# A change to a kernel

A Trainium2 kernel in raw Bass. Each change is traced through the code before it is run; then its result is given, and at the end why.

## The inputs

From the reference program:

~~~python
kernel_name = 'mk_macaron_d2_jaxref_r8_3435a4'
~~~

The reference program's inputs, by name, type and shape:

~~~text
L0_attn_x: float32 [16, 256, 128]
L0_attn_wq: float32 [128, 1024]
L0_attn_wk_down: float32 [128, 64]
L0_attn_wv_down: float32 [128, 64]
L0_attn_wk_up: float32 [32, 128]
L0_attn_wv_up: float32 [32, 128]
L0_attn_wo: float32 [1024, 128]
L0_ffn_router_w: float32 [8, 128]
L0_ffn_expert_fc: float32 [8, 128, 512]
L0_ffn_expert_proj: float32 [8, 128, 512]
L1_attn_Wq: float32 [128, 128]
L1_attn_Wk: float32 [128, 32]
L1_attn_Wv: float32 [128, 32]
L1_attn_Wo: float32 [128, 128]
L1_ffn_router_w: float32 [32, 128]
L1_ffn_router_bias: float32 [32]
L1_ffn_gate_w: float32 [32, 128, 128]
L1_ffn_up_w: float32 [32, 128, 128]
L1_ffn_down_w: float32 [32, 128, 128]
L1_ffn_sgate_w: float32 [512, 128]
L1_ffn_sup_w: float32 [512, 128]
L1_ffn_sdown_w: float32 [128, 512]
~~~

## The kernel

This version passes the check below. Parts that the changes do not touch are left out, as marked.

~~~python
import numpy as np
import concourse.bass as bass
from concourse import mybir
from contextlib import ExitStack
F32, F16, BF16, I32, U32 = (mybir.dt.float32, mybir.dt.float16, mybir.dt.bfloat16, mybir.dt.int32,
                            mybir.dt.uint32)
ALU = mybir.AluOpType
ACT = mybir.ActivationFunctionType
AX = mybir.AxisListType
P = 128
D = 128
TOKENS = 4096
NT = TOKENS // P
# ... lines 14 to 17 left out
SX, SW, SP = 2.0 ** 8, 2.0 ** 8, 2.0 ** 10
# ... lines 19 to 39 left out
HEADS, KV, LAT = 8, 2, 32
# ... lines 41 to 46 left out
        self.sem, self.base = sem, 0
    def at(self, n):
        return self.sem, n + self.base
def stepped(eng, first, last, body, unroll=4):
# ... lines 51 to 63 left out
def wait(eng, signal, n):
    if not is_static(n) or n > 0:
        eng.wait_ge(*signal.at(n))
def build(nc, a, out, phases=None):
    phases = phases or PHASES
    ctx = ExitStack()
    with ctx:
        def sb(name, shape, dt):
            return ctx.enter_context(nc.sbuf_tensor(name, shape, dt))
        def signal(name):
            return Signal(ctx.enter_context(nc.semaphore(name)))
        X = sb("X", [P, NT * D], F32)
# ... lines 76 to 87 left out
        IDH = sb("IDH", [P, P], F16)
        IDF = sb("IDF", [P, P], F32)
# ... lines 90 to 112 left out
        def area(shape, dt, start=None):
            if start is not None:
                area_at[0] = start
            n = int(np.prod(shape))
            words = n if dt == F32 else -(-n // 2)
            v = AREA[:, area_at[0]:area_at[0] + words]
            area_at[0] += words
            assert area_at[0] <= AREA_WORDS
            v = v if dt == F32 else v.bitcast(dt)
            if len(shape) == 2:
                v = v.rearrange("p (a b) -> p a b", b=shape[1])
            if len(shape) == 3:
                v = v.rearrange("p (a b c) -> p a b c", b=shape[1], c=shape[2])
            return v
# ... lines 127 to 145 left out
        QS = area([3, 2048], F16, 0)
# ... lines 147 to 156 left out
        LNSP0 = area([1], F32)
        PB0 = [area([2, 1536], F16) for _ in range(2)]
        MT = area([2, 256], F16)
        MX0 = area([2, 8], F32)
        RC0 = area([8], F32)
        OHL = [area([256], F16) for _ in range(2)]
        OTB0 = area([512], F16)
        KS = XNH.rearrange("p (b v k) -> p b v k", v=KV, k=256)
        WST0 = PF[:, :, :].rearrange("p a b -> p (a b)")
        WQT, WOH, WKS, WVS, WUK, WUV = (WST0[:, c:c + n] for c, n in (
# ... lines 167 to 173 stand in the diff
        RF = area([2, 160], F32)
# ... lines 175 to 191 stand in the diff
            return PS[:, b:b + n, :].rearrange("p b c -> p (b c)")
        query_rows = nc.dram_tensor("query_rows", [2, 2, P, KV * 256], F16, kind="Internal").ap()
        for L in (L0, L1):
            L.xs = [nc.dram_tensor(f"slots_{L.tag}_{q}", [L.part_blocks * P, D], F32, kind="Internal").ap()
                    for q in range(L.parts)]
            L.ys = [nc.dram_tensor(f"results_{L.tag}_{q}", [L.part_blocks * P, D], F32, kind="Internal").ap()
                    for q in range(L.parts)]
        x_loaded, bias_loaded = signal("x_loaded"), signal("bias_loaded")
        staged = [signal(f"weights_staged{u}") for u in range(3)]
        w_hi, w_lo, w_down = signal("weights_hi"), signal("weights_lo"), signal("weights_down")
        zeros, filled = signal("zeros_ready"), {L.tag: signal("slots_zeroed_" + L.tag) for L in (L0, L1)}
# ... lines 203 to 232 left out
        def product3(psum, lhs, rhs, start=True, stop=True, **kw):
            nc.tensor.matmul(psum, lhs[0], rhs[0], start=start, stop=False, **kw)
            nc.tensor.matmul(psum, lhs[0], rhs[1], start=False, stop=False, **kw)
            return nc.tensor.matmul(psum, lhs[1], rhs[0], start=False, stop=stop, **kw)
        def setup_sync(sp):
            sp.dma_start(X[:, :].rearrange("p (t d) -> p t d", d=D),
                         a["x"].rearrange("(t p) d -> p t d", p=P)).then_inc(x_loaded.sem, 16)
            sp.dma_start(BIAS[:, :], a["bias"]).then_inc(bias_loaded.sem, 16)
            for n, (src, hi, lo, m) in enumerate(splits):
# ... lines 242 to 244 left out
                if n == 2:
# ... lines 246 to 248 left out
                    for dst, name in ((PJ[:, :], "pj"), (WGU[:, 0, :], "wg"), (WGU[:, 1, :], "wu"), (WD[:, :], "wd"),
                                      (SD[:, :], "sd")):
                        sp.dma_start(dst, a[name]).then_inc(w_down.sem, 16)
# ... lines 252 to 258 left out
        def setup_pool(pool):
            nc.gpsimd.memset(IDF[:, :], 0.0).then_inc(cst_step.sem, 1)
# ... lines 261 to 272 left out
            nc.gpsimd.tensor_copy(IDH[:, :], IDF[:, :]).then_inc(consts.sem, 1)
        def split_scalar(act, first, last):
            for n, (src, hi, lo, m) in list(enumerate(splits))[first:last]:
                act.wait_ge(*staged[n % 3].at(16 * (n // 3 + 1)))
                nc.scalar.activation(hi, STG[:, n % 3, :m], ACT.Copy, scale=SW).then_inc(w_hi.sem, 1)
        def split_vector(dve, first, last):
            for n, (src, hi, lo, m) in list(enumerate(splits))[first:last]:
                dve.wait_ge(*w_hi.at(n + 1))
                nc.vector.scalar_tensor_tensor(out=lo, in0=STG[:, n % 3, :m], scalar=SW, in1=hi,
                                               op0=ALU.mult, op1=ALU.subtract).then_inc(w_lo.sem, 1)
        class Chain:
            def __init__(self, eng, sig, n=0):
                self.eng, self.sig, self.n = eng, sig, n
            def __call__(self, ins):
                self.n += 1
                ins.then_inc(self.sig.sem, 1)
                self.eng.wait_ge(*self.sig.at(self.n))
        def statistics(tile):
            return nc.vector.bn_stats(STAT[:, bass.ds(tile, 1), :].rearrange("p a b -> p (a b)"),
                                      X[:, bass.ds(tile * D, D)]).then_inc(ln_stat.sem, 1)
# ... lines 293 to 323 left out
        def ln_transpose(pe, g, at=0):
# ... lines 325 to 330 left out
        def ln_half(act, g, at=0):
# ... lines 332 to 334 left out
        def ln_rest(dve, g, at=0):
            dve.wait_ge(*ln_hi.at(g + 1))
            nc.vector.tensor_tensor(XT[:, g * 2 * GC + GC:(g + 1) * 2 * GC], banks(at + g % 2),
                                    XT[:, g * 2 * GC:g * 2 * GC + GC], ALU.subtract).then_inc(ln_xt.sem, 1)
# ... lines 339 to 346 left out
        def ln_vector(dve, first, link):
# ... lines 348 to 352 left out
            dve.wait_ge(*ln_stat.at(NT))
# ... lines 354 to 372 left out
        def route_tensor(pe, L):
            for q in range(L.parts):
# ... lines 375 to 382 left out
                nc.tensor.transpose(banks(5)[0:1, 0:P], BEX[:, :], IDF[:, :]).then_inc(rt_brow.sem, 1)
# ... lines 384 to 391 left out
        def route_part(dve, L, q, link):
# ... lines 393 to 413 left out
            if L is L1:
                nc.vector.tensor_tensor(ex, lg, M8[:, tq, 0:1].to_broadcast([P, TQ, E]),
                                        ALU.subtract).then_inc(rt_shift.sem, 1)
                nc.vector.tensor_tensor(W4[:, tq, :], M8[:, tq, 0:4], M8[:, tq, 0:1].to_broadcast([P, TQ, 4]),
                                        ALU.subtract).then_inc(rt_shift.sem, 1)
# ... lines 419 to 424 left out
            else:
                link(nc.vector.tensor_tensor(SLOT[:, :ET], OH[0][:, :ET], OH[1][:, :ET], ALU.add))
                link(nc.vector.tensor_tensor(PICK[:, :ET], OH[2][:, :ET], OH[3][:, :ET], ALU.add))
                nc.vector.tensor_tensor(MH[:, :ET], SLOT[:, :ET], PICK[:, :ET], ALU.add).then_inc(rt_choice.sem, 1)
# ... lines 429 to 485 left out
        def route_scalar(act, L):
            if L is L1:
                ex = EX[:, :L.ET]
                for q in range(L.parts):
                    for n, v in enumerate((ex, W4[:, q * L.tiles:(q + 1) * L.tiles, :])):
                        act.wait_ge(*rt_shift.at(2 * q + n + 1))
                        nc.scalar.activation(v, v, ACT.Exp).then_inc(rt_exp.sem, 1)
# ... lines 493 to 512 left out
        def shared_tensor(pe, half, k=None):
# ... lines 514 to 562 left out
        def shared_scalar(act, half, k=None):
            def columns(g):
                wait(act, sh_t, g + 1)
                wait(act, sh_y, g)
                nc.scalar.activation(turned_rows, banks(4), ACT.Copy).then_inc(sh_tc.sem, 1)
            def group(g):
                for j in range(SC):
# ... lines 570 to 574 left out
                    nc.scalar.activation(HA[:, (j % 2) * GC:(j % 2 + 1) * GC], banks(j % 2), ACT.Silu,
                                         scale=1.0 / (SX * SW)).then_inc(sh_silu.sem, 1)
# ... lines 577 to 592 left out
        def shared_add(dve, g):
            dve.wait_ge(*sh_y.at(g + 1))
            x = X[:, bass.ds(g * GC, GC)]
            nc.vector.scalar_tensor_tensor(out=x, in0=banks(7), scalar=L1.YC, in1=x,
                                           op0=ALU.mult, op1=ALU.add).then_inc(sh_add.sem, 1)
        def shared_group_vector(dve, g):
            for j in range(SC):
# ... lines 600 to 602 left out
                nc.vector.scalar_tensor_tensor(out=HS[:, g % 2, j * GC:(j + 1) * GC], in0=banks(2 + j % 2),
                                               scalar=1.0 / (SX * SW), in1=HA[:, (j % 2) * GC:(j % 2 + 1) * GC],
                                               op0=ALU.mult, op1=ALU.mult).then_inc(sh_h.sem, 1)
# ... lines 606 to 785 left out
        def top4_scalar(act):
            L = L1
            def result(s, u):
# ... lines 789 to 791 left out
                nc.scalar.activation(YS[:, u % 2, :], banks(6 + u % 2), ACT.Copy).then_inc(bl_y.sem, 1)
                store_result(act, L, s, u, s // L.part_steps if is_static(s) else part[0])
            part = [0]
            def x_copy(s, u):
# ... lines 796 to 798 left out
                nc.scalar.activation(XTF[:, u % 2, :], banks(u % 2), ACT.Copy).then_inc(bl_xt.sem, 1)
# ... lines 800 to 821 left out
        def top4_step_vector(dve, s, u):
# ... lines 823 to 832 left out
            nc.vector.scalar_tensor_tensor(out=HF[:, v, :4 * P].rearrange("p (j h) -> p j h", h=P), in0=got,
                                           scalar=1.0 / SX, in1=HA[:, :4 * P].rearrange("p (j h) -> p j h", h=P),
                                           op0=ALU.mult, op1=ALU.mult).then_inc(bl_h.sem, 1)
# ... lines 836 to 839 left out
        def blocks_scalar(act, L):
            HCOL, XCOL, YCOL = L.J * L.HC * P, L.J * P, L.J * D
            def x_hi(s, u):
# ... lines 843 to 845 left out
                nc.scalar.activation(XTB[:, u % 2, :XCOL], banks(u % 2)[:, :XCOL], ACT.Copy).then_inc(bl_xhi.sem, 1)
# ... lines 847 to 870 left out
        def blocks_vector(dve, L, last):
            HCOL, XCOL = L.J * L.HC * P, L.J * P
            def xt(s, u):
                dve.wait_ge(*bl_xhi.at(s + 1))
                nc.vector.tensor_tensor(XTB[:, u % 2, XCOL:2 * XCOL], banks(u % 2)[:, :XCOL], XTB[:, u % 2, :XCOL],
                                        ALU.subtract).then_inc(bl_xt.sem, 1)
            def step(s, u):
# ... lines 878 to 886 left out
                nc.vector.scalar_tensor_tensor(out=HF[:, v, :HCOL], in0=banks(2 + 2 * v, 2), scalar=1.0 / (SX * SW),
                                               in1=HA[:, :HCOL], op0=ALU.mult, op1=ALU.mult).then_inc(bl_h.sem, 1)
# ... lines 889 to 979 left out
        def write_groups(sp, L):
            for g in range(NG):
                sp.wait_ge(*cb_add[L.slot[g]].at(L.turn[g] + 1))
                t = slice(g * GT, (g + 1) * GT)
                sp.dma_start(out.rearrange("(t p) d -> p t d", p=P)[:, t, :],
                             X[:, g * GC:(g + 1) * GC].rearrange("p (t d) -> p t d", d=D)).then_inc(written.sem, 16)
        def combine_vector(dve, L, k, link, nxt):
            last = not k
# ... lines 988 to 1036 left out
        def combine_scalar(act, k, nxt):
            ln_base(k)
            for g in range(0, NG, 2):
                for n in (g, g + 1):
                    ln_half(act, n)
                if nxt == "attn0":
                    attn0_head(act, g // 2, attn0_weights_scalar, q_hi, k_hi, v_hi)
        def combine_tensor(pe, k, L, nxt):
            ln_base(k)
            for g in range(0, NG, 2):
                for n in (g, g + 1):
                    ln_transpose(pe, n)
                if L:
                    for n in (g, g + 1):
                        ln_logits(pe, L, n)
                if nxt == "attn0":
# ... lines 1053 to 1068 stand in the diff
             "weights", "constants", "weight_products", "weights_hi", "weights_lo", "k_products", "k_hi", "k_lo",
             "v_products", "v_hi", "v_lo", "q_products", "q_hi", "q_lo", "scores_upper", "max_upper",
             "scores_lower", "max_lower", "max_transposed", "max_copied", "scores_by_key", "exp",
             "p_hi", "p_lo", "values", "sums_inverted", "values_normed", "values_hi", "values_lo",
             "values_transposed", "values_t_copied", "projected", "added"))
        a_qw = [signal(f"attn0_q_written{u}") for u in range(2)]
        a_qr = [signal(f"attn0_q_read{u}") for u in range(3)]
        a_mr = [signal(f"attn0_max_row{u}") for u in range(2)]
        SCALE0 = float(P) ** -0.5 / (SX * SX)
        def exists(u):
            return 0 <= u < UNITS
        def q_batch(t, back):
            b, odd = divmod(t + 6 - back, 2)
# ... lines 1082 to 1089 left out
        def attn0_weights_sync(sp):
            for dst, name in ((WQT, "wqT"), (WOH, "woh"), (WKS, "wkd"), (WVS, "wvd"), (WUK, "wkuT"), (WUV, "wvuP")):
                sp.dma_start(dst, a[name]).then_inc(a_w.sem, 16)
# ... lines 1093 to 1104 left out
        def attn0_weights_scalar(act):
            act.wait_ge(*a_prod.at(1))
            for w, src in attn0_weights():
                nc.scalar.activation(w[0], src, ACT.Copy, scale=SW).then_inc(a_whi.sem, 1)
        def attn0_weights_vector(dve):
            for n, (w, src) in enumerate(attn0_weights()):
                dve.wait_ge(*a_whi.at(n + 1))
                nc.vector.scalar_tensor_tensor(out=w[1], in0=src, scalar=SW, in1=w[0], op0=ALU.mult,
                                               op1=ALU.subtract).then_inc(a_wlo.sem, 1)
        def attn0_sync(sp):
# ... lines 1115 to 1120 left out
            def q_read(b):
# ... lines 1122 to 1124 left out
                for n, h in enumerate((0, 0, 1)):
                    src = query_rows[b % 2, h].rearrange("(r l) (v q) -> l v r q", l=LAT, v=KV)
                    dst = QS[n * LAT:(n + 1) * LAT, (b + 1) % 3, :].rearrange("l (v r q) -> l v r q", v=KV, r=4)
                    sp.dma_start(dst, src).then_inc(a_qr[b % 3].sem, 16)
# ... lines 1129 to 1144 left out
        def attn0_pool(pool):
            nc.gpsimd.memset(VP0.rearrange("p t (v c) -> p (t v) c", c=65)[:, :, LAT], 1.0).then_inc(a_cst.sem, 1)
            nc.gpsimd.memset(LNSP0, LOGSP).then_inc(a_cst.sem, 1)
            nc.gpsimd.tensor_copy(IDB[:, :], IDF[:, :]).then_inc(a_cst.sem, 1)
# ... lines 1149 to 1156 left out
            for half in range(2):
                pool.wait_ge(*ln_xt.at((half + 1) * NG // 2))
                nc.gpsimd.memset(XNH[96:97, half * NT * D:(half + 1) * NT * D], MSCALE).then_inc(a_cst.sem, 1)
                pool.wait_ge(*a_cst.at(7 + half))
# ... lines 1161 to 1189 left out
        def q_hi(act, b):
            act.wait_ge(*a_q.at(b + 1))
            wait(act, a_qw[b % 2], 16 * (b // 2))
            nc.scalar.activation(QHL[:, b % 2, 0:512], banks(7), ACT.Copy, scale=1.0 / SW).then_inc(a_qhi.sem, 1)
        def k_hi(act, b):
            act.wait_ge(*a_k.at(b + 1))
            nc.scalar.activation(KS[0:96, b, :, :].rearrange("p v k -> p (v k)"), banks(K_BANKS[b % 4])[0:96, :],
                                 ACT.Copy, scale=1.0 / SW).then_inc(a_khi.sem, 1)
        def v_hi(act, n):
            act.wait_ge(*a_v.at(n + 1))
            v = VP0[:, n * 8:(n + 1) * 8, :].rearrange("p t (v c) -> p (t v) c", c=65)
            nc.scalar.activation(v[:, :, 0:LAT], banks(5).rearrange("p (t c) -> p t c", c=LAT), ACT.Copy,
                                 scale=1.0 / SW).then_inc(a_vhi.sem, 1)
# ... lines 1203 to 1208 left out
        def k_lo(dve, b):
            dve.wait_ge(*a_khi.at(b + 1))
            k = KS[32:64, b, :, :].rearrange("p v k -> p (v k)")
            nc.vector.scalar_tensor_tensor(out=k, in0=banks(K_BANKS[b % 4])[32:64, :], scalar=1.0 / SW, in1=k,
                                           op0=ALU.mult, op1=ALU.subtract).then_inc(a_klo.sem, 1)
        def v_lo(dve, n):
# ... lines 1215 to 1232 left out
        def attn0_tensor(pe):
# ... lines 1234 to 1278 left out
            def values(u):
                b, kv = divmod(u, 2)
                wait(pe, a_plo, u + 1)
                wait(pe, a_olo, u)
                for q in range(2):
                    for r in range(4):
                        o = (q * 4 + r) * 33
                        for k in range(q + 1):
                            at = 1024 + r * P if k else r * 256 + q * P
                            p = [PB0[n][:, u % 2, at:at + P] for n in range(2)]
                            v = VP0[:, 2 * b + k, kv * 65:(kv + 1) * 65]
                            nc.tensor.matmul(banks(5)[:, o:o + 33], p[0], v[:, 0:33], start=k == 0, stop=False)
                            nc.tensor.matmul(banks(5)[:, o:o + 32], p[0], v[:, 33:65], start=False, stop=False)
                            ins = nc.tensor.matmul(banks(5)[:, o:o + 33], p[1], v[:, 0:33], start=False, stop=k == q)
                ins.then_inc(a_pv.sem, 1)
            def values_turned(u):
                wait(pe, a_olo, u + 1)
                wait(pe, a_mc, min(u + 5, UNITS))
                for n in range(2):
                    for q in range(2):
                        at = (n * 2 + q) * P
                        ins = nc.tensor.transpose(banks(6).bitcast(F16)[:, at:at + P], OHL[n][:, q * P:(q + 1) * P],
                                                  IDH[:, :])
                ins.then_inc(a_ot.sem, 1)
# ... lines 1303 to 1336 left out
        def attn0_scalar(act):
            def values_hi(u):
# ... lines 1339 to 1348 left out
            def exp(u):
# ... lines 1350 to 1353 left out
            def p_hi(u):
                act.wait_ge(*a_ex.at(u + 1))
                wait(act, a_pv, u - 1)
                nc.scalar.activation(PB0[0][:, u % 2, :], PF[:, u % 2, :], ACT.Copy).then_inc(a_phi.sem, 1)
# ... lines 1358 to 1367 left out
        def attn0_vector(dve, last):
            def max_upper(u):
                dve.wait_ge(*a_s.at(u + 1))
                wait(dve, a_mt, u - 1)
                nc.vector.reduce_max(MX0[:, u % 2, 4:8], PS[:, 0:2, :].rearrange("p b (r k) -> p (b r) k", k=256),
                                     axis=AX.X).then_inc(a_max.sem, 1)
# ... lines 1374 to 1377 left out
            def norm(u):
                dve.wait_ge(*a_pv.at(u + 1))
                o = banks(5)[:, 0:264].rearrange("p (h c) -> p h c", c=33)
                nc.vector.reciprocal(RC0[:, :], o[:, :, LAT]).then_inc(a_rc.sem, 1)
                dve.wait_ge(*a_rc.at(u + 1))
                nc.vector.tensor_tensor(o[:, :, 0:LAT], o[:, :, 0:LAT],
                                        RC0[:, :].unsqueeze(2).to_broadcast([P, 8, LAT]), ALU.mult
                                        ).then_inc(a_on.sem, 1)
            def values_lo(u):
# ... lines 1387 to 1392 left out
            def values_copy(u):
                dve.wait_ge(*a_ot.at(u + 1))
                wait(dve, a_out, u)
                nc.vector.tensor_copy(OTB0, banks(6).bitcast(F16)[:, 0:512]).then_inc(a_oc.sem, 1)
            def add(u):
# ... lines 1398 to 1401 left out
                nc.vector.scalar_tensor_tensor(out=x, in0=banks(7)[:, 0:2 * D], scalar=1.0 / (SX * SW), in1=x,
                                               op0=ALU.mult, op1=ALU.add).then_inc(a_add.sem, 1)
# ... lines 1404 to 1425 left out
        ATTN0_COUNTS.update({s: UNITS for s in (a_s, a_max, a_s0, a_max0, a_mt, a_mc, a_st, a_ex, a_phi, a_plo,
                                                a_pv, a_rc, a_on, a_ohi, a_olo, a_ot, a_oc, a_out, a_add)})
        ATTN0_COUNTS.update({s: 16 * BATCH // 2 for s in a_qw})
        ATTN0_COUNTS.update({s: 48 * len(range(u, BATCH, 3)) for u, s in enumerate(a_qr)})
        ATTN0_COUNTS.update({s: 64 * UNITS // 2 for s in a_mr})
        MSCALE = 2.0 ** 14
        SCALE1 = float(D) ** -0.5 / (SX * SX)
        bank1 = banks(1).bitcast(F16)
        def rows(g, odd):
            n = g % 2 * 2 + odd
# ... lines 1436 to 1443 stand in the diff
            for c in range(-5, 3):
                turn(0, c)
# ... lines 1446 to 1455 stand in the diff
            pool.wait_ge(*ln_norm.at(NG))
            for q in QP:
# ... lines 1458 to 1468 stand in the diff
                wait(pool, b_ktr, t)
                carry_wait()
                k8 = RF[:, c % 2, P:160].rearrange("p (g c) -> p g c", c=8).unsqueeze(2).to_broadcast([P, 4, 2, 8])
                nc.gpsimd.tensor_copy(KP[:, :, :, 0:8], k8)
                nc.gpsimd.tensor_copy(KP[:, :, :, 16:24], k8).then_inc(b_pstep.sem, 1)
                wait(pool, b_pstep, 2 * t + 1)
                nc.gpsimd.tensor_tensor(KP[:, :, :, 8:16], k8, KP[:, :, :, 0:8], ALU.subtract
                                        ).then_inc(b_pack_k.sem, 1)
            def pack_q(i, c):
                t = i * 8 + c
                wait(pool, b_q2tr, t - 3)
                carry_wait()
                q8, qp = RF[:, c % 2, 0:P].rearrange("p (h c) -> p h c", c=8), QP[c % 4]
                nc.gpsimd.memset(qp[:, :, 24], 0.0)
                nc.gpsimd.tensor_copy(qp[:, :, 0:8], q8)
# ... lines 1484 to 1506 stand in the diff
                wait(pe, b_q1, t + 1)
                wait(pe, b_kt, (i * 4 + c // 2) * 2 + 2)
                wait(pe, b_max, 4 * t + g)
                for half in range(2):
                    for odd in range(2):
                        q = (g // 2 * 2 + half) * P
                        ins = nc.tensor.matmul(banks(2 + odd)[:, half * 256:(half + 1) * 256],
                                               QT1[rows(g, odd), c % 2, q:q + P], KT[rows(g, odd), c // 2 % 4, g // 2, :],
                                               start=True, stop=True)
                ins.then_inc(b_s.sem, 1)
            def by_key(i, c, g):
                t = i * 8 + c
                wait(pe, b_q2, t + 1)
                wait(pe, b_exp, 4 * t + g)
                q = g // 2 * 2 * P
                for k in range(2):
                    for odd in range(2):
                        ins = nc.tensor.matmul(banks(4 + odd)[:, k * 256:(k + 1) * 256],
# ... lines 1525 to 1547 stand in the diff
                for n in range(4):
                    ins = nc.tensor.transpose(bank1[:, n * P:(n + 1) * P],
                                              QP[c % 4][:, 4 * n:4 * n + 4, :].rearrange("p r c -> p (r c)"), IDH[:, :])
                ins.then_inc(sig.sem, 1)
            def turn(i, c):
                t = i * 8 + c
                for g in range(4):
                    if tile_exists(i, c):
# ... lines 1556 to 1576 stand in the diff
                            wait(pe, b_q2, t + 2)
                        else:
                            wait(pe, b_q1, t + 3)
                        for n in range(2):
                            ins = nc.tensor.transpose(bank1[:, n * P:(n + 1) * P],
# ... lines 1582 to 1587 stand in the diff
                        wait(pe, b_pack, t + 4)
                        if tile_exists(i, c + 4):
                            wait(pe, b_kt, t + 5)
# ... lines 1591 to 1661 stand in the diff
                                               in1=COS[:, c % 2, :], op0=ALU.mult, op1=ALU.mult)
# ... lines 1663 to 1687 stand in the diff
                if tile_exists(i, c + 1):
                    wait(dve, b_max, 4 * t + 8)
                    wait(dve, b_q1tr, t + 2)
                    nc.vector.tensor_scalar(QP[(c + 1) % 4][:, :, 24], MX[:, (c + 1) % 2, :], -1.0 / MSCALE, None,
                                            ALU.mult).then_inc(b_m.sem, 1)
                for g in range(4):
                    if tile_exists(i, c + 2):
                        wait(dve, b_s, 4 * t + g + 9)
# ... lines 1696 to 1740 stand in the diff
            c.update({x: L.parts for x in (rt_choice, rt_pos, rt_bex, rt_brow, rt_tab, rt_row)})
            c.update({dp_sent[q]: 16 * L.tiles * L.K for q in range(L.parts)})
            for u in range(2):
                c.update({bl_st[u]: 8 * L.steps})
            for u in range(4):
                c.update({cb_got[u]: 16 * GT * L.K * L.slot[:NG - (L is L1)].count(u), cb_add[u]: L.slot.count(u)})
            for u in range(4):
                c[bl_load[u]] = 4 * L.steps
            if L is L1:
                c.update({bl_xhi: 0, bl_ht: L.steps, bl_hc: L.steps})
# ... lines 1751 to 1765 left out
        def each_phase(run):
# ... lines 1767 to 1769 left out
            for n, ph in enumerate(phases):
# ... lines 1771 to 1780 left out
                if ph == "attn1":
                    ready = [(b_oadd.sem, b_oadd.base)]
# ... lines 1783 to 1785 left out
        def _(sp):
# ... lines 1787 to 1802 left out
        def _(pool):
# ... lines 1804 to 1815 left out
        def _(act):
# ... lines 1817 to 1846 left out
        def _(dve):
# ... lines 1848 to 1872 left out
        def _(pe):
# ... lines 1874 to 1913 left out
def layout(v):
    def c(x):
        return np.ascontiguousarray(x)
# ... lines 1917 to 1927 left out
    return {
# ... lines 1929 to 1932 left out
        "wg": c(np.asarray(v["L1_ffn_gate_w"]).transpose(2, 0, 1).reshape(D, -1)),
        "wu": c(np.asarray(v["L1_ffn_up_w"]).transpose(2, 0, 1).reshape(D, -1)),
        "wd": c(np.asarray(v["L1_ffn_down_w"]).transpose(2, 0, 1).reshape(P, -1)),
        "sg": c(np.asarray(v["L1_ffn_sgate_w"]).T),
        "su": c(np.asarray(v["L1_ffn_sup_w"]).T),
        "sd": c(np.asarray(v["L1_ffn_sdown_w"]).reshape(D, 4, P).transpose(2, 1, 0).reshape(P, -1)),
        "rw1": c(np.asarray(v["L1_ffn_router_w"]).T),
        "bias": c(np.broadcast_to(np.asarray(v["L1_ffn_router_bias"]), (P, 32))),
        "wqT": c(np.asarray(v["L0_attn_wq"]).reshape(D, HEADS, P).transpose(2, 1, 0).reshape(P, -1)),
        "woh": c(np.asarray(v["L0_attn_wo"]).reshape(HEADS, P, D).transpose(1, 0, 2).reshape(P, -1)),
# ... lines 1943 to 1949 stand in the diff
        "wvuP": padded(np.asarray(v["L0_attn_wv_up"]).T),
    }
def kernel(**inputs):
    import concourse.bacc as bacc
    from concourse.bass_utils import run_bass_kernel_spmd
    nc = bacc.Bacc("TRN2", target_bir_lowering=False, num_devices=1)
    laid = layout(inputs)
    arrays = {f"in_{n}": laid[n] for n in INS}
    aps = {n: nc.dram_tensor(f"in_{n}", laid[n].shape, F32, kind="ExternalInput").ap() for n in INS}
# ... lines 1959 to 1962 left out
~~~

## The check

Each version is built for the chip and then run in the instruction-level simulator with its race detector on. The run must end, and the outputs must be finite and agree with the reference within bounds. A version can fail by a data race, a semaphore race, a deadlock, NaN or inf, wrong values, a read of memory that it has not written, or a refusal by the build. The simulator fills memory that was never written with NaN and refuses most reads of bytes that still belong to an earlier tile.

## Change 1, to the kernel above

~~~diff
--- before.py
+++ after.py
@@ -167,7 +167,7 @@
             (0, 1024), (1024, 1024), (2048, 192), (2240, 64), (2304, 32), (2336, 512)))
         MASKF = PB0[0][:, :, :].rearrange("p a b -> p (a b)")[:, 0:1024].bitcast(F32)
         AW = [area([352], F16, 0), area([352], F16)]
-        AO = [area([D], F16) for _ in range(2)]
+        AOF = area([D], F32)
         COS, SIN = (area([2, 160], F32) for _ in range(2))
         LNSP = area([1], F32)
         RT = area([2, 160], F32)
@@ -175,17 +175,15 @@
         QP = [area([16, 32], F16) for _ in range(4)]
         KP = area([4, 2, 32], F16)
         KT = area([4, 2, 2 * P], F16)
-        VP = area([NT, 68], F16)
+        V32 = area([8, 4, 32], F32)
         QT1, QT2 = (area([2, 512], F16) for _ in range(2))
         MX = area([2, 16], F32)
-        PF1 = area([4, 1024], F32)
-        PB1 = [area([4, 1024], F16) for _ in range(2)]
-        OS = area([16 * 17], F32)
+        PF1 = [area([4, 1024], F32) for _ in range(2)]
+        OS = area([4 * P], F32)
         ON = area([16, 8], F32)
         RC = area([16], F32)
-        ONB = [area([P], F16) for _ in range(2)]
-        OTB = area([2 * P], F16)
-        WST = PF1[:, 0, 0:352 + P]
+        OT = area([P], F32)
+        WST = PF1[0][:, 0, 0:352]
         STG = area([3, 2048], F32, 7680)
         PS = ctx.enter_context(nc.psum_tensor("PS", [P, 8, 512], F32))
         def banks(b, n=1):
@@ -1053,16 +1051,15 @@
                     attn0_head(pe, g // 2, attn0_weights_tensor, q_product, kv_products, None)
         bl_st = [bl_st, signal("block_stored1")]
         bl_ht, bl_hc = signal("block_hidden_turned"), signal("block_hidden_copied")
-        (b_w, b_cst, b_whi, b_wlo, b_pstep, b_proj, b_rope, b_vhi, b_vlo, b_pack, b_ktr, b_kt, b_q1tr, b_q1,
-         b_m, b_q2tr, b_q2, b_oc, b_on, b_ohi, b_olo, b_otr, b_ot, b_y, b_oadd, b_nstep, b_rstep, b_s, b_max, b_st,
-         b_exp, b_phi, b_plo, b_pv) = (signal("attn1_" + n) for n in (
+        (b_w, b_cst, b_whi, b_wlo, b_pstep, b_proj, b_rope, b_v, b_pack, b_ktr, b_kt, b_q1tr, b_q1,
+         b_m, b_q2tr, b_q2, b_oc, b_vt, b_on, b_otr, b_ot, b_y, b_oadd, b_nstep, b_rstep, b_s, b_max, b_st,
+         b_exp, b_pv) = (signal("attn1_" + n) for n in (
              "weights", "constants", "weights_hi", "weights_lo", "pack_steps", "projected", "rotated",
-             "v_hi", "v_lo", "packed", "k_transposed", "k_copied", "q_transposed", "q_copied", "max_written",
-             "q_max_transposed", "q_max_copied", "values_copied", "values_normed", "values_hi", "values_lo",
+             "v_copied", "packed", "k_transposed", "k_copied", "q_transposed", "q_copied", "max_written",
+             "q_max_transposed", "q_max_copied", "values_copied", "values_turned", "values_normed",
              "values_transposed", "values_t_copied", "output", "added", "norm_steps", "rotation_steps",
-             "scores_by_query", "max", "scores_by_key", "exp", "p_hi", "p_lo0", "values"))
+             "scores_by_query", "max", "scores_by_key", "exp", "values"))
         b_pack_k = signal("attn1_k_packed")
-        b_plo = [b_plo, signal("attn1_p_lo1")]
         (a_w, a_cst, a_prod, a_whi, a_wlo, a_k, a_khi, a_klo, a_v, a_vhi, a_vlo, a_q, a_qhi, a_qlo, a_s, a_max,
          a_s0, a_max0, a_mt, a_mc, a_st, a_ex, a_phi, a_plo, a_pv, a_rc, a_on, a_ohi, a_olo, a_ot, a_oc,
          a_out, a_add) = (signal("attn0_" + n) for n in (
@@ -1436,8 +1433,6 @@
             return slice(32 * n, 32 * (n + 1))
         def by_group(buf, g):
             return buf.rearrange("p (a b c d) -> p a c d b", a=2, b=2, c=2)[:, g // 2, g % 2, :, :]
-        def wait_split(eng, i, c, g):
-            wait(eng, b_plo[g % 2], 2 * (i * 8 + c) + g // 2 + 1)
         def tile_exists(i, c):
             return not is_static(i) or 0 <= c < NT
         def tile_turns(eng, turn):
@@ -1446,10 +1441,10 @@
             with eng.Fori(0, (NT - 8) // 8) as i:
                 for c in range(3, 11):
                     turn(i, c)
-            for c in range(NT - 5, NT + 2):
+            for c in range(NT - 5, NT + 3):
                 turn(0, c)
         def attn1_sync(sp):
-            for dst, name in ((WST[:, 0:352], "aqkv"), (WST[:, 352:], "awo"),
+            for dst, name in ((WST, "aqkv"), (AOF, "awo"),
                               (COS[:, :, :], "acos"), (SIN[:, :, :], "asin")):
                 sp.dma_start(dst, a[name]).then_inc(b_w.sem, 16)
         def attn1_pool(pool):
@@ -1458,11 +1453,11 @@
                 nc.gpsimd.memset(q[:, :, :], 0.0).then_inc(b_cst.sem, 1)
             nc.gpsimd.memset(KP[:, :, :, :], 0.0).then_inc(b_cst.sem, 1)
             nc.gpsimd.memset(LNSP, LOGSP).then_inc(b_cst.sem, 1)
-            ones = VP[:, :, :].rearrange("p t (g c) -> p t g c", c=17)[:, :, :, 8]
-            nc.gpsimd.memset(ones, 1.0).then_inc(b_cst.sem, 1)
+            nc.gpsimd.memset(V32, 0.0).then_inc(b_cst.sem, 1)
             pool.wait_ge(*b_cst.at(7))
             nc.gpsimd.memset(KP[:, :, :, 24], MSCALE).then_inc(b_cst.sem, 1)
-            pool.wait_ge(*b_cst.at(8))
+            nc.gpsimd.memset(V32[:, :, :, 8], 1.0).then_inc(b_cst.sem, 1)
+            pool.wait_ge(*b_cst.at(9))
             def pack_k(i, c):
                 t = i * 8 + c
                 wait(pool, b_rope, t + 1)
@@ -1484,23 +1479,14 @@
                 nc.gpsimd.tensor_copy(qp[:, :, 8:16], q8).then_inc(b_pstep.sem, 1)
                 wait(pool, b_pstep, 2 * t + 2)
                 nc.gpsimd.tensor_tensor(qp[:, :, 16:24], q8, qp[:, :, 0:8], ALU.subtract).then_inc(b_pack.sem, 1)
-            def plo(i, c, g):
-                wait(pool, b_phi, 4 * (i * 8 + c) + g + 1)
-                nc.gpsimd.tensor_tensor(PB1[1][:, g, :], PF1[:, g, :], PB1[0][:, g, :],
-                                        ALU.subtract).then_inc(b_plo[1].sem, 1)
             def turn(i, c):
                 if tile_exists(i, c + 4):
                     pack_k(i, c + 4)
-                if tile_exists(i, c - 1):
-                    plo(i, c - 1, 3)
-                if tile_exists(i, c + 4):
                     pack_q(i, c + 4)
-                if tile_exists(i, c):
-                    plo(i, c, 1)
             tile_turns(pool, turn)
         def attn1_tensor(pe):
-            pe.wait_ge(*b_wlo.at(2))
-            pe.wait_ge(*b_cst.at(8))
+            pe.wait_ge(*b_wlo.at(1))
+            pe.wait_ge(*b_cst.at(9))
             pe.wait_ge(*ln_xt.at(NG))
             def scores(i, c, g):
                 t = i * 8 + c
@@ -1525,23 +1511,30 @@
                                                KT[rows(g, odd), c // 2 % 4, g // 2, k * P:(k + 1) * P],
                                                QT2[rows(g, odd), c % 2, q:q + 2 * P], start=True, stop=True)
                 ins.then_inc(b_st.sem, 1)
-            def values(i, c, g):
+            def values(i, c, n):
                 t = i * 8 + c
-                wait_split(pe, i, c, g)
-                if g == 0:
-                    wait(pe, b_oc, t)
-                for r in range(4):
-                    o = (4 * g + r) * 17
-                    for k in range(2):
-                        v = VP[:, bass.ds(i * 8 + c // 2 * 2 + k, 1), g * 17:(g + 1) * 17].rearrange("p a c -> p (a c)")
-                        at = (r % 2 * 4 + k * 2 + r // 2) * P
-                        p = [PB1[n][:, g, at:at + P] for n in range(2)]
-                        nc.tensor.matmul(banks(6)[:, o:o + 17], p[0], v, start=k == 0, stop=False)
-                        ins = nc.tensor.matmul(banks(6)[:, o:o + 9], p[1], v[:, 0:9], start=False, stop=k == 1)
+                odd, k = divmod(n, 2)
+                wait(pe, b_exp, 4 * t + 4)
+                wait(pe, b_oc, t)
+                for g in range(4):
+                    at = odd * 512 + k * 256
+                    ins = nc.tensor.matmul(banks(6)[32 * g:32 * (g + 1), odd * 256:(odd + 1) * 256],
+                                           V32[:, (c // 2 * 2 + k) % 8, g, :], PF1[c % 2][:, g, at:at + 256],
+                                           start=k == 0, stop=k == 1)
                 ins.then_inc(b_pv.sem, 1)
+            def values_turned(i, c):
+                t = i * 8 + c
+                wait(pe, b_oc, t + 1)
+                wait(pe, b_on, t)
+                for odd in range(2):
+                    for half in range(2):
+                        at, r = (odd * 2 + half) * P, 2 * half + odd
+                        ins = nc.tensor.transpose(banks(7)[:, r * P:(r + 1) * P], OS[:, at:at + P], IDF[:, :])
+                ins.then_inc(b_vt.sem, 1)
             def project(i, c):
                 t = i * 8 + c
-                wait(pe, b_vlo, t)
+                wait(pe, b_rope, t)
+                wait(pe, b_oadd, t - 7)
                 x = [XT[:, bass.ds((i * 2 + c // 4) * 2 * GC + n * GC + c % 4 * P, P)] for n in range(2)]
                 product3(banks(0)[:, 0:352], x, [AW[n][:, :] for n in range(2)]).then_inc(b_proj.sem, 1)
             def q_four(c, sig):
@@ -1556,21 +1549,21 @@
                         by_key(i, c, g)
                     if tile_exists(i, c + 2):
                         scores(i, c + 2, g)
-                    before = c - 1 if g < 3 else c
-                    if tile_exists(i, before):
-                        values(i, before, (g - 3) % 4)
+                    if g > 0 and tile_exists(i, c - 1):
+                        values(i, c - 1, g - 1)
+                    if g == 3 and tile_exists(i, c - 1):
+                        values(i, c - 1, 3)
                     if g == 0 and tile_exists(i, c + 1):
                         wait(pe, b_m, t + 2)
                         wait(pe, b_q1, t + 3 if tile_exists(i, c + 2) else NT)
                         wait(pe, b_q2, t + 1)
                         q_four(c + 1, b_q2tr)
-                    if g == 1 and tile_exists(i, c - 2):
-                        wait(pe, b_olo, t - 1)
-                        wait(pe, b_oadd, t - 2)
-                        for n in range(2):
-                            ins = nc.tensor.transpose(banks(7).bitcast(F16)[:, n * P:(n + 1) * P], ONB[n][:, :],
-                                                      IDH[:, :])
-                        ins.then_inc(b_otr.sem, 1)
+                    if g == 0 and tile_exists(i, c - 3):
+                        wait(pe, b_on, t - 2)
+                        wait(pe, b_rope, t + 5 if tile_exists(i, c + 4) else NT)
+                        wait(pe, b_oadd, t - 3)
+                        nc.tensor.transpose(banks(0)[:, 352:480], ON[:, :, :].rearrange("p h c -> p (h c)"),
+                                            IDF[:, :]).then_inc(b_otr.sem, 1)
                     if g == 1 and tile_exists(i, c + 4):
                         wait(pe, b_pack_k, t + 5)
                         if tile_exists(i, c + 1):
@@ -1582,6 +1575,11 @@
                                                       KP[:, 2 * n:2 * n + 2, :, :].rearrange("p g r c -> p (g r c)"),
                                                       IDH[:, :])
                         ins.then_inc(b_ktr.sem, 1)
+                    if g == 1 and tile_exists(i, c - 2):
+                        values_turned(i, c - 2)
+                    if g == 1 and tile_exists(i, c - 3):
+                        wait(pe, b_ot, t - 2)
+                        nc.tensor.matmul(banks(0)[:, 352:480], OT, AOF, start=True, stop=True).then_inc(b_y.sem, 1)
                     if g == 2 and tile_exists(i, c + 5):
                         project(i, c + 5)
                     if g == 2 and tile_exists(i, c + 3):
@@ -1591,71 +1589,61 @@
                         else:
                             wait(pe, b_q2, t + 2)
                         q_four(c + 3, b_q1tr)
-                    if g == 3 and tile_exists(i, c - 2):
-                        wait(pe, b_ot, t - 1)
-                        product3(banks(7)[:, 0:D], [OTB[:, n * P:(n + 1) * P] for n in range(2)],
-                                 [AO[n][:, :] for n in range(2)]).then_inc(b_y.sem, 1)
             tile_turns(pe, turn)
         def attn1_scalar(act):
             act.wait_ge(*b_w.at(64))
-            for n, (w, c, m) in enumerate(((AW, 0, 352), (AO, 352, P))):
-                nc.scalar.activation(w[0][:, :], WST[:, c:c + m], ACT.Copy, scale=SW).then_inc(b_whi.sem, 1)
-            act.wait_ge(*b_cst.at(8))
+            nc.scalar.activation(AW[0], WST, ACT.Copy, scale=SW).then_inc(b_whi.sem, 1)
+            act.wait_ge(*b_cst.at(9))
             def exp(i, c, g):
                 n = 4 * (i * 8 + c) + g
                 wait(act, b_st, n + 1)
-                if tile_exists(i, c - 1):
-                    wait_split(act, i, c - 1, g)
-                nc.scalar.activation(PF1[:, g, :], banks(4, 2), ACT.Exp, bias=LNSP[:, 0:1],
+                if tile_exists(i, c - 2):
+                    wait(act, b_pv, 4 * (i * 8 + c) - 4)
+                nc.scalar.activation(PF1[c % 2][:, g, :], banks(4, 2), ACT.Exp, bias=LNSP[:, 0:1],
                                      scale=SCALE1).then_inc(b_exp.sem, 1)
-            def phi(i, c, g):
-                n = 4 * (i * 8 + c) + g
-                wait(act, b_exp, n + 1)
-                wait(act, b_pv, n - 3)
-                nc.scalar.activation(PB1[0][:, g, :], PF1[:, g, :], ACT.Copy).then_inc(b_phi.sem, 1)
+            def values_copy(i, c):
+                t = i * 8 + c
+                wait(act, b_pv, 4 * t + 4)
+                wait(act, b_vt, t)
+                nc.scalar.activation(OS, banks(6), ACT.Copy).then_inc(b_oc.sem, 1)
             def turn(i, c):
                 t = i * 8 + c
                 for g in range(4):
                     if tile_exists(i, c):
                         exp(i, c, g)
                     if g == 0 and tile_exists(i, c - 2):
-                        wait(act, b_on, t - 1)
+                        values_copy(i, c - 2)
+                    if g == 0 and tile_exists(i, c - 3):
                         wait(act, b_otr, t - 2)
-                        nc.scalar.activation(ONB[0][:, :], ON[:, :, :].rearrange("p h c -> p (h c)"), ACT.Copy
-                                             ).then_inc(b_ohi.sem, 1)
+                        wait(act, b_y, t - 3)
+                        nc.scalar.activation(OT, banks(0)[:, 352:480], ACT.Copy).then_inc(b_ot.sem, 1)
                     if g == 2 and tile_exists(i, c + 4):
                         wait(act, b_ktr, t + 5)
                         wait(act, b_st, 4 * (2 * (i * 4 + (c + 4) // 2) - 5))
                         nc.scalar.activation(KT[:, (c + 4) // 2 % 4, :, c % 2 * P:(c % 2 + 1) * P],
                                              bank1[:, 0:256].rearrange("p (g k) -> p g k", g=2), ACT.Copy
                                              ).then_inc(b_kt.sem, 1)
-                    if g == 3 and tile_exists(i, c - 1):
-                        wait(act, b_pv, 4 * t)
-                        wait(act, b_on, t - 1)
-                        nc.scalar.activation(OS[:, :], banks(6)[:, 0:272], ACT.Copy).then_inc(b_oc.sem, 1)
                     if g == 3 and tile_exists(i, c + 5):
                         wait(act, b_proj, t + 6)
-                        v = VP[:, bass.ds(t + 5, 1), :].rearrange("p t (g c) -> p (t g) c", c=17)
-                        nc.scalar.activation(v[:, :, 0:8], banks(0)[:, 320:352].rearrange("p (g c) -> p g c", c=8),
-                                             ACT.Copy, scale=1.0 / SW).then_inc(b_vhi.sem, 1)
+                        if tile_exists(i, c - 2):
+                            wait(act, b_pv, 4 * t - 4)
+                        nc.scalar.activation(V32[:, (c + 5) % 8, :, 0:8],
+                                             banks(0)[:, 320:352].rearrange("p (g c) -> p g c", c=8),
+                                             ACT.Copy, scale=1.0 / SW).then_inc(b_v.sem, 1)
                     if g == 3 and tile_exists(i, c + 3):
                         wait(act, b_q1tr, t + 4)
                         wait(act, b_s, 4 * t + 8)
                         nc.scalar.activation(QT1[:, (c + 3) % 2, :], bank1[:, 0:512], ACT.Copy
                                              ).then_inc(b_q1.sem, 1)
-                    before = c - 1 if g < 1 else c
-                    if tile_exists(i, before):
-                        phi(i, before, (g - 1) % 4)
             tile_turns(act, turn)
         def attn1_vector(dve, last):
-            for n, (w, c, m) in enumerate(((AW, 0, 352), (AO, 352, P))):
-                dve.wait_ge(*b_whi.at(n + 1))
-                nc.vector.scalar_tensor_tensor(out=w[1][:, :], in0=WST[:, c:c + m], scalar=SW, in1=w[0][:, :],
-                                               op0=ALU.mult, op1=ALU.subtract).then_inc(b_wlo.sem, 1)
-            dve.wait_ge(*b_cst.at(8))
+            dve.wait_ge(*b_whi.at(1))
+            nc.vector.scalar_tensor_tensor(out=AW[1], in0=WST, scalar=SW, in1=AW[0], op0=ALU.mult,
+                                           op1=ALU.subtract).then_inc(b_wlo.sem, 1)
+            dve.wait_ge(*b_cst.at(9))
             def rope(i, c):
                 t = i * 8 + c
-                wait(dve, b_vhi, t + 1)
+                wait(dve, b_v, t + 1)
                 wait(dve, b_pack, t - 1)
                 wait(dve, b_rope, t)
                 nc.vector.scalar_tensor_tensor(out=RT[:, 0, :], in0=banks(0)[:, 0:160], scalar=1.0 / SW,
@@ -1663,25 +1651,16 @@
                 nc.vector.scalar_tensor_tensor(out=RT[:, 1, :], in0=banks(0)[:, 160:320], scalar=1.0 / SW,
                                                in1=SIN[:, c % 2, :], op0=ALU.mult, op1=ALU.mult
                                                ).then_inc(b_rstep.sem, 1)
-                vp = VP[:, bass.ds(t, 1), :].rearrange("p t (g c) -> p (t g) c", c=17)
-                nc.vector.scalar_tensor_tensor(out=vp[:, :, 9:17],
-                                               in0=banks(0)[:, 320:352].rearrange("p (g c) -> p g c", c=8),
-                                               scalar=1.0 / SW, in1=vp[:, :, 0:8], op0=ALU.mult,
-                                               op1=ALU.subtract).then_inc(b_vlo.sem, 1)
                 wait(dve, b_rstep, t + 1)
                 nc.vector.tensor_tensor(RF[:, c % 2, :], RT[:, 0, :], RT[:, 1, :], ALU.add).then_inc(b_rope.sem, 1)
-            def plo(i, c, g):
-                wait(dve, b_phi, 4 * (i * 8 + c) + g + 1)
-                nc.vector.tensor_tensor(PB1[1][:, g, :], PF1[:, g, :], PB1[0][:, g, :],
-                                        ALU.subtract).then_inc(b_plo[0].sem, 1)
             def norm(i, c):
                 t = i * 8 + c
-                wait(dve, b_oc, t + 1)
-                os = OS[:, :].rearrange("p (h c) -> p h c", c=17)
-                nc.vector.tensor_tensor(ON[:, :, :], os[:, :, 0:8], os[:, :, 9:17], ALU.add)
-                nc.vector.reciprocal(RC[:, :], os[:, :, 8]).then_inc(b_nstep.sem, 1)
+                wait(dve, b_vt, t + 1)
+                wait(dve, b_otr, t)
+                o = banks(7).rearrange("p (n c) -> p n c", c=32)
+                nc.vector.reciprocal(RC[:, :], o[:, :, 8]).then_inc(b_nstep.sem, 1)
                 wait(dve, b_nstep, t + 1)
-                nc.vector.tensor_tensor(ON[:, :, :], ON[:, :, :], RC[:, :].unsqueeze(2).to_broadcast([P, 16, 8]),
+                nc.vector.tensor_tensor(ON[:, :, :], o[:, :, 0:8], RC[:, :].unsqueeze(2).to_broadcast([P, 16, 8]),
                                         ALU.mult).then_inc(b_on.sem, 1)
             def turn(i, c):
                 t = i * 8 + c
@@ -1696,45 +1675,28 @@
                         nc.vector.reduce_max(by_group(MX[:, c % 2, :], g),
                                              PS[:, 2:4, :].rearrange("p b (r k) -> p b r k", k=256), axis=AX.X
                                              ).then_inc(b_max.sem, 1)
-                    if g == 1 and tile_exists(i, c):
-                        plo(i, c, 0)
                     if g == 0 and tile_exists(i, c + 1):
                         wait(dve, b_q2tr, t + 2)
                         wait(dve, b_st, 4 * t)
                         nc.vector.tensor_copy(QT2[:, (c + 1) % 2, :], bank1[:, 0:512]).then_inc(b_q2.sem, 1)
-                    if g == 0 and tile_exists(i, c - 2):
-                        wait(dve, b_ohi, t - 1)
-                        nc.vector.tensor_tensor(ONB[1][:, :], ON[:, :, :].rearrange("p h c -> p (h c)"),
-                                                ONB[0][:, :], ALU.subtract).then_inc(b_olo.sem, 1)
-                    if g == 0 and tile_exists(i, c - 1):
-                        plo(i, c - 1, 2)
+                    if g == 1 and tile_exists(i, c - 3):
+                        wait(dve, b_y, t - 2)
+                        x = X[:, bass.ds((t - 3) * D, D)]
+                        nc.vector.scalar_tensor_tensor(out=x, in0=banks(0)[:, 352:480], scalar=1.0 / SX, in1=x,
+                                                       op0=ALU.mult, op1=ALU.add).then_inc(b_oadd.sem, 1)
                     if g == 2 and tile_exists(i, c - 2):
-                        wait(dve, b_otr, t - 1)
-                        wait(dve, b_y, t - 2)
-                        nc.vector.tensor_copy(OTB[:, :], banks(7).bitcast(F16)[:, 0:2 * P]).then_inc(b_ot.sem, 1)
-                    if g == 1 and not last and tile_exists(i, c - 3):
+                        norm(i, c - 2)
+                    if g == 3 and not last and tile_exists(i, c - 3):
                         wait(dve, b_oadd, t - 2)
                         statistics(t - 3)
                     if g == 3 and tile_exists(i, c + 5):
                         rope(i, c + 5)
-                    if g == 3 and tile_exists(i, c - 1):
-                        wait(dve, b_olo, t - 1)
-                        norm(i, c - 1)
-                    if g == 3 and tile_exists(i, c - 2):
-                        wait(dve, b_y, t - 1)
-                        x = X[:, bass.ds((t - 2) * D, D)]
-                        nc.vector.scalar_tensor_tensor(out=x, in0=banks(7)[:, 0:D], scalar=1.0 / (SX * SW), in1=x,
-                                                       op0=ALU.mult, op1=ALU.add).then_inc(b_oadd.sem, 1)
             tile_turns(dve, turn)
-            if not last:
-                dve.wait_ge(*b_oadd.at(NT))
-                statistics(NT - 1)
-        ATTN1_COUNTS = {b_w: 64, b_cst: 8, b_whi: 2, b_wlo: 2, b_pack_k: NT, b_pstep: 2 * NT}
-        ATTN1_COUNTS.update({s: NT for s in (b_proj, b_rope, b_vhi, b_vlo, b_pack, b_ktr, b_kt, b_q1tr, b_q1, b_m,
-                                             b_q2tr, b_q2, b_oc, b_on, b_ohi, b_olo, b_otr, b_ot, b_y, b_oadd,
-                                             b_nstep, b_rstep)})
-        ATTN1_COUNTS.update({s: 4 * NT for s in (b_s, b_max, b_st, b_exp, b_phi, b_pv)})
-        ATTN1_COUNTS.update({s: 2 * NT for s in b_plo})
+        ATTN1_COUNTS = {b_w: 64, b_cst: 9, b_whi: 1, b_wlo: 1, b_pack_k: NT, b_pstep: 2 * NT}
+        ATTN1_COUNTS.update({s: NT for s in (b_proj, b_rope, b_v, b_pack, b_ktr, b_kt, b_q1tr, b_q1, b_m,
+                                             b_q2tr, b_q2, b_on, b_otr, b_ot, b_y, b_oadd, b_nstep, b_rstep)})
+        ATTN1_COUNTS.update({s: NT for s in (b_oc, b_vt)})
+        ATTN1_COUNTS.update({s: 4 * NT for s in (b_s, b_max, b_st, b_exp, b_pv)})
         def moe_counts(L):
             c = {rt_step: route_steps(L), bl_tr: L.steps, bl_xt: L.steps, bl_up: L.steps, bl_act: L.steps,
                  bl_xhi: L.steps, bl_h: L.steps, bl_dn: L.steps, bl_y: L.steps}
@@ -1943,7 +1905,7 @@
         "wkd": c(np.asarray(v["L0_attn_wk_down"]).reshape(D, KV, 1, LAT).repeat(3, 2).reshape(D, -1)),
         "wvd": c(np.asarray(v["L0_attn_wv_down"])),
         "aqkv": c(np.concatenate([aq, ak, swapped(aq), swapped(ak), av], 1)),
-        "awo": c(np.asarray(v["L1_attn_Wo"])),
+        "awo": c(np.asarray(v["L1_attn_Wo"]).reshape(4, 4, 8, D).transpose(1, 0, 2, 3).reshape(D, D)),
         "acos": cos,
         "asin": sin,
         "wkuT": c(np.asarray(v["L0_attn_wk_up"]).T),
~~~

### Trace

1. Hunks in order.
- Buffers: `AO` becomes fp32 `AOF`; `VP` becomes the 8-slot ring `V32`; `PF1` becomes two fp32 buffers; `PB1`, `ONB`, `OTB` go; `OS` grows to 512 words, `OT` is new, `WST` shrinks to 352.
- Signals: the split signals go; `b_v`, `b_vt` arrive.
- `wait_split` goes; `tile_turns` gains one turn.
- Sync and Pool: `awo` lands in `AOF`; `b_cst` reaches 9; Pool loses `plo`.
- Tensor: new `values` (bank 6), `values_turned` (bank 7), `ON` transpose and output product (bank 0, columns 352:480).
- Scalar: `exp` alternates buffers; `values_copy`, `OT` copy, V into the ring.
- Vector: `norm` reads bank 7; the add reads bank 0; statistics move.
- Counts and the `awo` layout change.

2. Space. New area words: 352+128+640+1+320+320+1024+128+1024+1024+1024+32+8192+512+128+16+128 = 14993. The old sum is 14945, so growth is 48 words (192 bytes). `AREA_WORDS` is left out; `STG` shows at least 7680+6144 = 13824. The limit cannot be formed, and a small risk stays. All fp32 views start on whole words, so alignment holds.

3. Signals. The tuple has 13+15+2 = 30 names, and the strings number 7+7+5+6+5 = 30, in matching order. Each declared name, and `b_pack_k`, has a count. `b_cst`: four `QP`, `KP`, `LNSP`, `V32` give 7, then the `KP` and `V32` columns give 9. `V32[:, :, :, 8]` is set only after the wait for 7. `b_pv` rises four times a tile, matching 4*NT.

4. Turns. Prologue c is -5..2, the loop makes 3 trips of c = 3..10 (t = 3..26), and the epilogue is 27..34. Tile 31 is output at c-3 = 31, c = 34, which is inside `range(NT - 5, NT + 3)`. In the loop t+5 is at most 31. Tile 31's statistics run at turn 34, replacing the removed tail.

5. Does the layout agree? `by_key` puts odd*512 + k*256 + half*128 + query into banks 4 and 5, which `exp` copies unchanged. `values` takes `at = odd * 512 + k * 256`, giving 32 rows per g and 256 queries. `values_turned` reads (odd*2+half)*P and writes r = 2*half+odd, so the bank 7 column is r*128+g*32+c and `ON` index n = 4r+g. The old order was 4g+r with r%2 odd and r//2 half. `reshape(4, 4, 8, D).transpose(1, 0, 2, 3)` yields row order (r, g, c). They agree.

6. Scaling. Bank 0 holds V times SX*SW; the copy scales by 1/SW. `AOF` is unscaled, so the product carries SX and the add uses 1/SX. Column 8 of `V32` is 1.0, so its row is the sum of the weights and the SP factor cancels. Columns 9 to 31 were zeroed, so no unwritten bytes are multiplied.

7. Are the bank 6 matmuls legal and safe? The operands are fp32, K=128, M=32, N=256, with output partitions starting at 0, 32, 64, 96. The Trainium skill's TensorE page allows a column tile at those starts, and its PSUM page allows different column tiles in one bank on disjoint partitions. `start=k == 0` clears a bank by quadrant: n=0,1 finish the odd=0 group before n=2 starts odd=1, so no open sum loses its bits. All 128 partitions by 512 columns are written before the copy.

8. Bank 6 and `OS` ordering. At t=1, `values` waits `b_exp` 8 and `b_oc` 1. `values_copy` of tile 1 waits `b_pv` 8 and `b_vt` 1, so tile 0's transposes have read `OS`. `values_turned` of tile 1 waits `b_oc` 2 and `b_on` 1, so `norm` of tile 0 has left bank 7. Both halves close.

9. Does the V ring overwrite a live slot? At turn c the write is tile t+5, replacing t-3. An odd tile t-2 still uses t-3 as its pair. The wait is `b_pv` 4t-4, which covers tiles through t-2. At c=3, slot 0 waits for 8, tiles 0 and 1. For c below 2 the slots reached are at most 6, unused. For an even tile the partner's V comes first because `scores` waits `b_kt` for both tiles, `b_kt` follows `b_ktr` and `pack_k`, which waits `b_rope`, which waits `b_v`.

10. `PF1` reuse. `exp` of tile t waits `b_pv` 4t-4, so tile t-2's four steps are complete. `WST` is in `PF1[0]`; the first exp needs scores, and PE starts after `b_wlo` 1, after both readers. `AOF` is complete because `b_whi` follows `b_w` 64, all four DMAs.

11. Bank 0 now has two uses. In turn c=10, t=10: PE's `ON` transpose (tile 7) waits `b_on` 8, `b_rope` 15 and `b_oadd` 7. `b_rope` 15 means tile 14's projection was read by ScalarE (`b_v`) and VectorE. ScalarE copies after `b_otr` 8; the product waits `b_ot` 8; the add waits `b_y` 8; then `project` of tile 15 waits `b_rope` 15 and `b_oadd` 8, exactly tile 7's add. ScalarE's next bank 0 read waits `b_proj`, and rope waits `b_v`. No two engines overlap. The product3 `start` clears bits over the bank, but the 352:480 results are single closed writes. When no projection remains (c≥27), the next transpose still waits `b_oadd` t-3.

12. `ON`, `RC`, `OT`. `norm` of tile t waits `b_otr` t before rewriting `ON`; that also orders `RC`, since the transpose waited `b_on`. The reciprocal's reader waits `b_nstep`. `OT` is rewritten after `b_y` t-3. Each VectorE instruction has at most one PSUM input.

13. Can the new waits form a cycle? Turn c: PE g0 transposes `ON` from `norm(c-3)`, VectorE turn c-1 g2. ScalarE g0 does exp(c,0), then copies tile c-2, whose last values came at PE turn c-1 g3, then waits `b_otr` from PE g0. PE g1 needs exp(c,0), `b_oc` and `b_ot`, all ScalarE g0, and QT2 from VectorE g0. VectorE g1 adds after PE g1's `b_y`; PE g2 projects after that add. VectorE g2 norms after PE g1's `b_vt`. ScalarE g3 waits `b_proj` from PE g2 and `b_pv` 4t-4 from turn c-1. Rope at VectorE g3 follows `b_v`. Every edge points backwards.

14. Pool. `pack_k` of c+4 waits `b_rope` t+5, made in turn c-1. `pack_q` waits `b_q2tr` t+1, from PE turn c-1 g0. The removed `plo` calls were the only writers of `b_plo`, and all shown waiters are gone. `carry_wait` and the phase joins are left out; printed lines give them only unchanged names.

15. Weighing. No fault was found. The riskiest new access is bank 0 shared by projection and output, closed by `wait(pe, b_rope, t + 5 ...)` with `wait(pe, b_oadd, t - 7)`. The remaining doubt is the unseen area limit and fp32 column tiles at the builder. The forecast is a pass.

Verdict before the run: it passes the check (chance of passing: 83 in 100).

### Result

The version passed the check.

## Why change 1 passed

A near version failed with a data race:

~~~text
PsumBankConflict: PSUM bank conflict (core 0): Activation READ(PS) and the earlier DVE READ(PS) both use PSUM bank 0, partitions 0-31, and nothing orders them: the earlier instruction is DVE instruction #1644 and engine Activation is only synchronized with DVE instructions through #1642.
[cut]
~~~

From that version to this one (the hunks that bear on the fault; 11 others are left out):

~~~diff
--- before.py
+++ after.py
@@ -1647,5 +1644,5 @@
             def rope(i, c):
                 t = i * 8 + c
-                wait(dve, b_proj, t + 1)
+                wait(dve, b_v, t + 1)
                 wait(dve, b_pack, t - 1)
                 wait(dve, b_rope, t)
~~~

The easiest place to break is bank 0, which ScalarE and VectorE both read after each projection. ScalarE copies `banks(0)[:, 320:352]` into `V32` once `b_proj` allows it, and `rope` reads `banks(0)[:, 0:160]` and `[:, 160:320]`. `wait(dve, b_v, t + 1)` makes `rope` wait for that copy. In the other direction, `project` has `wait(pe, b_rope, t)`, and the next copy needs the new `b_proj`. The kernel before the change held the same order with `wait(dve, b_vhi, t + 1)`.

The near version had `wait(dve, b_proj, t + 1)` in `rope`, so the copy and `rope` were released by the same signal and nothing ordered them. The message reports just this: Activation READ and DVE READ on bank 0, unordered. The pair is likely the V copy and one of the two `rope` reads; the message does not name them. The columns are disjoint, but the bank is what counts. The rule comes from the message, and the Trainium skill's PSUM page agrees: two engines reading one bank and quadrant together collide, with wrong data. So the near version would likely harm a chip run too (not run).

The change also puts the output transpose and product in bank 0; `b_rope`, `b_otr`, `b_ot`, `b_y` and `b_oadd` pass that bank between engines.

The trace in hindsight. The forecast was right. Step 11 decided it: it recorded that ScalarE's read waits `b_proj` and that "rope waits `b_v`", which is the order the near version lacked. Step 15 ranked a different pair of lines as the riskiest guard, but on the same bank. Recounted and matching: 14993 words with growth of 48, 30 signal names, `b_cst` 9, and at t=10 the waits `b_on` 8, `b_rope` 15, `b_oadd` 7 and then 8. Step 2 left the limit open because `AREA_WORDS` is not printed; step 14 rested on the unprinted `carry_wait` and phase joins. The pass settles for the checker that the area fits and that the fp32 column-tile matmuls build.

To carry over. When a change rewrites which signal releases a PSUM reader, check that ScalarE and VectorE reads of one bank are ordered with each other, even on disjoint columns; a shared wait on the producing matmul does not order them.
